# A change to a kernel

A Trainium2 kernel in raw Bass. Each change is traced through the code before it is run; then its result is given, and at the end why.

## The inputs

From the reference program:

~~~python
kernel_name = 'mk_xattn_ffn_d1_seqx_r8_88a702'
~~~

The reference program's inputs, by name, type and shape:

~~~text
x: float32 [1, 1024, 128]
ctx_1024: float32 [1, 6404, 128]
L0_xattn_Wq: float32 [128, 128]
L0_xattn_bq: float32 [128]
L0_xattn_Wk: float32 [128, 128]
L0_xattn_bk: float32 [128]
L0_xattn_Wv: float32 [128, 128]
L0_xattn_bv: float32 [128]
L0_xattn_Wo: float32 [128, 128]
L0_xattn_bo: float32 [128]
L0_ffn_ln1_w: float32 [128]
L0_ffn_ln1_b: float32 [128]
L0_ffn_ln2_w: float32 [128]
L0_ffn_ln2_b: float32 [128]
L0_ffn_Wqkv: float32 [128, 384]
L0_ffn_bqkv: float32 [384]
L0_ffn_Wo: float32 [128, 128]
L0_ffn_bo: float32 [128]
L0_ffn_gate_W: float32 [128, 8]
L0_ffn_fc1_w: float32 [8, 512, 128]
L0_ffn_fc1_b: float32 [8, 512]
L0_ffn_fc2_w: float32 [8, 128, 512]
L0_ffn_fc2_b: float32 [8, 128]
~~~

## The kernel

This version passes the check below. Parts that the changes do not touch are left out, as marked.

~~~python
from contextlib import ExitStack
import numpy as np
import concourse.bass as bass
from concourse import mybir
F32 = mybir.dt.float32
BF16 = mybir.dt.bfloat16
F32R = mybir.dt.float32r
U32 = mybir.dt.uint32
I32 = mybir.dt.int32
ALU = mybir.AluOpType
ACT = mybir.ActivationFunctionType
AX = mybir.AxisListType
P = 128
D = 128
H, HD = 16, 8
N = 1024
NB = N // P
SK = 6404
KT = SK // P
TAIL = SK - KT * P
HG = 4
NG = H // HG
QH = 512
NHALF = N // QH
UNITS = NG * NHALF
QB = QH // P
PAIRS = HG // 2
SPLIT = 2
TERMS = SPLIT * SPLIT * HD
MROWS = 3
ROWS = TERMS + MROWS
PARTS = 3
PROD = PARTS * PARTS * HD
ROWS1 = 96
ROWS2 = ROWS1 + PARTS
SKP = KT * P + 32
VC = HD + 1
STEP = 3
CW = 512
CHUNKS = -(-SK // CW)
KRING = 6
VG = -(-KT // 4)
E, F, FC = 8, 512, 4
SCALE = float(np.float32(1.0) / np.sqrt(np.float32(HD)))
EPS = 1e-5
TILES = HG * QB
SLOTS = 2
AHEAD = 2
SPU = 1 + HG * KT
APU = 1 + KT
LAG = 3
LAST = UNITS - 1
cwidth = lambda c: min(CW, SK - c * CW)
def order1():
    key_pieces = lambda c: [("kp", c, 0), ("kp", c, 1), ("k", c)]
    items = [("ln", 0), ("nx", 0)] + key_pieces(0) + [("xt", 0), ("kl", 0)] + key_pieces(1) + [("q", 0), ("ql", 0)]
    items += [("kl", 1)] + key_pieces(2) + [("kl", 2)] + key_pieces(3) + [("kl", 3)]
    halves = {(1, 6): ("ln", 1), (2, 4): ("nx", 1), (2, 7): ("xt", 1), (3, 1): ("q", 1), (3, 4): ("ql", 1)}
    slot = lambda u, i, x: [(w, u, i) + divmod(x, PAIRS) for w in ("hi", "lo")]
    for c in range(CHUNKS):
        tiles = min(4, KT - 4 * c)
# ... lines 62 to 71 left out
    items += [("parts", 0), ("vt", 0)]
    side = [(u, i, x) for u in range(1, UNITS) for i in range(CHUNKS) for x in range(QB * PAIRS)]
    held = []
    def take(weight):
        got = []
        while side and weight > 0:
            u, i, x = side.pop(0)
            got += slot(u, i, x)
            weight -= 1 if i < CHUNKS - 1 else 0.5
# ... lines 81 to 84 left out
            if (i, x) == (0, 2):
                held.append(("rows", u - 1))
        return got
    items += take(3) + [held.pop()] + take(2 * LAG - 3)
    for u in range(UNITS):
        for kt in range(KT):
            a, b = take(1), take(1)
            before = ("values",) + ((u, kt - 1) if kt else (u - 1, KT - 1))
            if u == LAST:
                early = EARLY_MAXIMA.get(kt, [])
                items += [("pair", u, kt, 0)] + early[:1] + [("pair", u, kt, 1)] + early[1:] + held
                items += [before + (x,) for x in ((2,) if kt else (0, 1))]
            else:
                items += [("score", u, kt, 0)] + a[:1] + [("score", u, kt, 1)] + a[1:]
                if kt or u:
                    items.append(before + (0,))
                items += [("score", u, kt, 2)] + b[:1] + [("score", u, kt, 3)] + b[1:] + held
                if kt or u:
                    items.append(before + (1,))
            held.clear()
            if u and kt == 0:
                items.append(("end", u - 1))
            if kt == 0:
                items.append(("tail", u))
            if u and kt == 1:
                held.append(("out", u - 1))
            if u == UNITS - 1 and kt in WAY_AT:
                items.append(("way", WAY_AT.index(kt)))
    return items + [("values", LAST, KT - 1, 2), ("end", LAST), ("out", LAST)]
WAY_AT = (3, 4, 11, 12)
EARLY_FROM = 20
def early_maxima():
    tiles = []
    for g in range(NG):
        slots = [("m0", g, (qb, t)) for qb in range(QB) for t in range(PAIRS)]
        tiles += [slots[0:2]] + [[x] for x in slots[2:]]
        tiles[-1].append(("m0parts", g))
        if g == 1:
            tiles.insert(len(tiles) - len(slots) + 2, [("m0rows", 0)])
    assert EARLY_FROM + len(tiles) <= KT
    return {EARLY_FROM + k: x for k, x in enumerate(tiles)}
EARLY_MAXIMA = early_maxima()
M0 = [x for kt in EARLY_MAXIMA for x in EARLY_MAXIMA[kt] if x[0] != "m0parts"]
M0_USE = {x: n for n, x in enumerate(M0)}
ITEMS1 = order1()
SLOTTED1 = [x for x in ITEMS1 if x[0] in ("hi", "rows", "out")]
USE1 = {x: n for n, x in enumerate(SLOTTED1)}
maxima_use = lambda u: USE1["rows", u]
output_use = lambda u: USE1["out", u]
PROJ = [({"kp": "k", "vp": "v"}.get(x[0], x[0]), x[1]) for x in ITEMS1
        if x[0] in ("vt", "nx", "xt") or x[0] in ("kp", "vp") and x[2] == 0]
PROJ_USE = {x: n for n, x in enumerate(PROJ)}
score_bank = lambda n: 4 + n % 3
PAIR_SLOTS = ((2, 4), (4, 6))
pair_slot = lambda kt, t: slice(*PAIR_SLOTS[(PAIRS * kt + t) % 2])
pair_exps = lambda p: SPU * LAST + 2 * (p + 1) + (p >= PAIRS)
TAIL_BANK = 6
EARLY = (6, 7, 4, 5, 6, 7)
proj_bank = lambda x: (EARLY + (6, 7))[min(PROJ_USE[x], len(EARLY) + PROJ_USE[x] % 2)]
USES0 = CHUNKS * QB * PAIRS
use_bank = lambda n: 2 * (n % 3 if n < USES0 else n % SLOTS)
def unit2(u):
    half, g = divmod(u, NG)
    return g, half
def kts2(half):
    return (half + 1) * QB
def slots2(half):
    return [(qb, t, c) for qb in range(QB) for t in range(PAIRS) for c in range(half + 1)]
def width2(half, qb, c):
    return ((qb + 1) * P, True) if c == half else (QH, False)
def cols2(half, kt):
    return max(0, kt - half * QB) * P
POST_PORTS = (0, 1, 3, 4, 6, 7)
WAY_PORTS = (0, 1, 4, 5, 6)
POST_AT = (1, 4, 7, 11, 14, 18, 23, 26)
def order2():
    HANDOVER = 200
    pe = lambda columns, passes=1: passes * columns / 1.8
    vector = lambda columns: 65 + columns / 0.96
    scalar = lambda columns: 50 + columns / 1.2
    side = [("rows", u, 0) for u in range(1, NG)]
    for u in range(NG, UNITS):
        side += [("max", u, x) for x in slots2(u // NG)]
        if u > NG:
            side.insert(len(side) - len(slots2(u // NG)) + AHEAD, ("rows", u - 1, 0))
    side.append(("rows", UNITS - 1, 0))
    main = [(w, u, x) for u in range(UNITS) for kt in range(kts2(u // NG) + 1)
            for w, x in ([("score", (kt, t)) for t in range(PAIRS)] if kt < kts2(u // NG) else [])
            + ([("values", kt - 1)] if kt else [])]
    way = [(0, 1800), (2500, 2000), (6000, 3500), (10500, 3500), (15500, 700), (18000, 1500), (20500, 2100)]
    staging = 16000
    items, now, dve, act = [], 0.0, 0.0, 0.0
    slot, scores = [0.0, 0.0], [0.0] * 3
    ready, exps, oa, outs = {("rows", 0): 0.0}, {}, {}, []
    ready.update({("parts", u): 0.0 for u in range(NG)})
    post = [(10000, 1500), (14000, 2000), (20000, 3500), (26000, 1500), (30000, 3000), (36000, 4500),
            (42000, 800), (46000, 800)]
    stage = post_stage = 0
    post_start = None
    while side or main:
        if post_start is not None and post_stage < len(post) and now >= post_start + post[post_stage][0]:
            items.append(("post", post_stage, 0))
            if post_stage in POST_PORTS:
                now = max(now, slot[0]) + 900
            dve = max(dve, now) + post[post_stage][1]
            if post_stage in POST_PORTS:
                slot = [slot[1], dve + HANDOVER]
            post_stage += 1
            continue
        if stage < len(way) and now >= way[stage][0]:
            items.append(("way", stage, 0))
            if stage in WAY_PORTS:
                now = max(now, slot[0]) + 900
            dve = max(dve, now) + way[stage][1]
            if stage in WAY_PORTS:
                slot = [slot[1], dve + HANDOVER]
            stage += 1
            continue
        starts = []
        free = slot[0]
        if outs and main[:1] != [] and oa[outs[0]] <= now or outs and not main:
            starts.append((max(now, free, oa[outs[0]]) - 1, 0, ("out", outs[0], 0)))
        if side and not (side[0][0] == "rows" and side[0][1] < NG and main and main[0][1] < side[0][1] - 1):
            w, u, t = side[0]
            after = ready["parts", u] if w == "rows" else 0.0
            if u == NG and w == "max" and t == (0, 0, 0):
                after = way[-1][0] + staging
            starts.append((max(now, free, after), 1, side[0]))
        if main:
            w, u, x = main[0]
            half = u // NG
            if w == "score" and ("rows", u) in ready:
                starts.append((max(now, scores[0], ready["rows", u]), 2, main[0]))
            if w == "values":
                starts.append((max(now, exps[u, x]), 2, main[0]))
        start, _, item = min(starts)
        items.append(item)
        w, u, x = item
        half = u // NG
        start = max(start, now)
        if w in ("max", "rows", "out"):
            if w == "max":
                w0, diagonal = width2(half, x[0], x[2])
                now = start + 60 + pe(w0)
                now += 300 * diagonal
                dve = max(dve, now + HANDOVER) + vector(2 * w0)
                if x == slots2(half)[-1]:
                    ready["parts", u] = dve + 1500
            if w == "rows":
                now = start + pe(QH, 2)
                dve = max(dve, now + HANDOVER) + vector(2 * QH)
                act = max(act, now + HANDOVER) + scalar(2 * QH)
                ready["rows", u] = max(act, dve) + HANDOVER
            if w == "out":
# ... lines 239 to 241 left out
                if u == NG - 1:
                    assert stage == len(way)
                    post_start = now
            slot = [slot[1], (max(dve, act) if w == "rows" else dve) + HANDOVER]
            if w != "out":
                side.pop(0)
        else:
            main.pop(0)
# ... lines 250 to 256 left out
            else:
                now = start + pe(columns, 4) + 60
                if x == kts2(half) - 1:
                    act = max(act, now + HANDOVER) + scalar(QH)
                    oa[u] = act + HANDOVER
                    outs.append(u)
    return items + [("out", u, 0) for u in outs]
ITEMS2 = order2()
SLOTTED2 = [x for x in ITEMS2 if x[0] in ("max", "rows", "out") or x[0] == "post" and x[1] in POST_PORTS
            or x[0] == "way" and x[1] in WAY_PORTS]
USE2 = {x: n for n, x in enumerate(SLOTTED2)}
def build(nc, A):
    ctx = ExitStack()
    with ctx:
        def sb(name, shape, dt=F32):
            return ctx.enter_context(nc.sbuf_tensor(name, shape, dt))
        def sem(name):
            return ctx.enter_context(nc.semaphore(name))
        ps = ctx.enter_context(nc.psum_tensor("ps", [P, 8, 512], F32))
        ACC = 7
        way0 = 2 * (output_use(UNITS - 2) % SLOTS)
        assert way0 == 0
        kparts = nc.dram_tensor("kparts", [SPLIT, P, SK], F32, kind="Internal").ap()
        qparts = nc.dram_tensor("qparts", [SPLIT, P, N], F32, kind="Internal").ap()
        k2parts = nc.dram_tensor("k2parts", [SPLIT, P, N], F32, kind="Internal").ap()
        q2parts = nc.dram_tensor("q2parts", [SPLIT, P, N], F32, kind="Internal").ap()
        def shared(*tensors):
            with ExitStack() as held:
                return [held.enter_context(nc.sbuf_tensor(*t)) for t in tensors]
        FLAT = 2 * PAIRS * SK * 2
# ... lines 287 to 302 left out
        TK = sb("TK", [P, NG, PAIRS, P], F32R)
        Vf = sb("Vf", [P, KT * H * VC + 32])
        V = Vf[:, 0:KT * H * VC].rearrange("p (t h c) -> p t h c", t=KT, h=H)
        V2 = V[:, 0:NB, :, :]
        VTAIL = sb("VTAIL", [P, NG, P])
        qf, q3 = shared(("qf", [P, N], F32), ("q3", [P, SPLIT, N], F32R))
        PR = sb("PR", [P, STEP, HG, QH])
        PRf = PR[:, :, :, :].rearrange("k a h q -> k (a h q)")
        PTAIL = sb("PTAIL", [P, QH])
        OA = sb("OA", [P, QH])
        OX = sb("OX", [P, NB, D])
        X = sb("X", [P, NB, D])
        Z = sb("Z", [P, NB, D])
        NX = sb("NX", [P, NB, D])
        XT = sb("XT", [P, N])
        PM = sb("PM", [P, HG, QB, CHUNKS])
# ... lines 319 to 324 left out
        RD = sb("RD", [P, QB, HG])
# ... lines 326 to 355 left out
        def split_place(half, k):
            base = w0 if half else 2 * H * QH
            a = base + 2 * k * (1 + SPLIT) * QH
            return (flat[:, a:a + 2 * QH].bitcast(F32),
                    flat[:, a + 2 * QH:a + 2 * (1 + SPLIT) * QH].bitcast(F32R).rearrange("p (j n) -> p j n", j=SPLIT))
        splits = [[split_place(half, k) for k in range(2)] for half in range(NHALF)]
        half_blocks = [slice(half * QB, (half + 1) * QB) for half in range(NHALF)]
        ctx_in = [sem(f"ctx_in{c}") for c in range(CHUNKS)]
        names = """x_in0 x_in1 wkv_in wq_in wv_in ident_in const_in late_in q3stored keys_in0 keys_in1 qu_in0 qu_in1 qu_in2 tk_in
            k_proj k_h k_l v_proj v_out ones_set key_ones q_zero ln_var ln_sqrt xn_ready xt_psum xt_ready q_proj q_f32 q_h
            q_l p1_ready p1_free max_parts shift_rows shift2_rows s_ready exp_done av_done acc_copied
            warm_set chain y_ready nx_ready nxt_psum nxt_ready v2_proj ot_psum ot_ready
            x_added qk_proj qk_f32 q2_h q2_l k2_h k2_l fixed2 m0_ready m0_free m0_parts causal v2_out q2stored k2stored q2_in0
            q2_in1 k2_in0 k2_in1 moe_in swapped_in n2_ready gate_d gate_e dg_ready post_psum post_read h_psum h_gelu
            g_psum h_gated h_used yt_copied yo_psum out_ready out_done""".split()
        S = {n: sem(n) for n in names}
# ... lines 372 to 385 left out
        for k in WAY_PORTS:
            n = BASE1 + USE2["way", k, 0]
            ways[1][k] = ((2 * (n % 2), 2 * (n % 2) + 1), S["p1_ready"], n + 1, S["p1_free"], n + 1)
        PORTS = [[], []]
# ... lines 390 to 394 left out
        def queries_out(eng, half):
            eng.wait_ge(S["q_l"], half + 1)
            q = slice(half * QH, (half + 1) * QH)
            eng.dma_start(qparts[:, :, q].rearrange("j p n -> p j n"), q3[:, :, q].bitcast(F32))\
               .then_inc(S["q3stored"], 16)
            eng.wait_ge(S["q3stored"], 16 * (half + 1))
        def queries_in(eng, u):
            g, half = divmod(u, NHALF)
            for i in range(SPLIT):
                src = qparts[i, g * HG * HD:(g + 1) * HG * HD, half * QH:(half + 1) * QH]\
                    .rearrange("(t r d) n -> r d t n", t=PAIRS, d=HD)
                for j in range(SPLIT):
                    for r in range(2):
                        row = 64 * r + (SPLIT * j + i) * HD
                        eng.dma_start(QU[row:row + HD, u % 3, :, :].bitcast(F32), src[r]).then_inc(qu_in[u % 3], 16)
# ... lines 410 to 412 left out
            def put(dst, src, s):
                sp.dma_start(dst, src).then_inc(s, 16)
# ... lines 415 to 428 left out
            def stage_keys(g, a, w, s):
                for j in range(SPLIT):
                    src = kparts[j, g * HG * HD:(g + 1) * HG * HD, a:a + w]\
                        .rearrange("(t r d) n -> r d t n", t=PAIRS, d=HD)
                    for i in range(SPLIT):
                        for r in range(2):
                            row = 64 * r + (SPLIT * j + i) * HD
                            put(keys[g % 2][row:row + HD, :, a:a + w].bitcast(F32), src[r], s)
            def stage_tail():
                for j in range(SPLIT):
                    src = kparts[j, :, KT * P:SK].rearrange("(g t r d) n -> t r d g n", g=NG, t=PAIRS, d=HD)
                    for i in range(SPLIT):
                        for h in range(HG):
                            t, r = divmod(h, 2)
                            row = 64 * r + (SPLIT * j + i) * HD
                            put(TK[row:row + HD, :, t, 32 * h:32 * h + TAIL].bitcast(F32), src[t, r], S["tk_in"])
            def store_keys(c):
                sp.wait_ge(S["k_l"], c + 1)
                a, w = c * CW, cwidth(c)
                put(kparts[:, :, a:a + w].rearrange("j p n -> p j n"), K3[:, c % KRING, :, 0:w].bitcast(F32), kstored[c % KRING])
            def first_stage(c):
                sp.wait_ge(kstored[c % KRING], 16 * (c // KRING + 1))
                stage_keys(0, c * CW, cwidth(c), first_keys[c])
# ... lines 452 to 508 left out
        def _(pool):
# ... lines 510 to 539 left out
            def fixed_rows(dst, value):
                for r in range(2):
                    for t in range(0, H // 2, 2):
                        pool.memset(dst[64 * r + TERMS:64 * r + 64, t:t + 2, :].bitcast(F32), value)\
                            .then_inc(S["fixed2"], 1)
            pool.wait_ge(S["av_done"], APU * (UNITS - 2))
            fixed_rows(Q20, 0.0)
# ... lines 547 to 551 left out
            fixed_rows(K21, 1.0)
            pool.wait_ge(S["fixed2"], 32)
            for what, u, x in ITEMS2:
                if what != "score" or x[1] != PAIRS - 1:
# ... lines 556 to 566 left out
        def _(act):
            def ln_sqrt(n, blocks=slice(0, NB)):
                act.wait_ge(S["ln_var"], n)
                act.activation(sd[:, blocks], ve[:, blocks], ACT.Sqrt).then_inc(S["ln_sqrt"], 1)
            def exp_tile(n, dst, src):
                act.wait_ge(S["s_ready"], n + 1)
                act.activation(dst, src, ACT.Exp).then_inc(S["exp_done"], 1)
# ... lines 574 to 640 left out
            def post(k, half):
                if k == 5:
                    act.wait_ge(S["gate_d"], half + 1)
                    act.activation(gts[:, 1, half_blocks[half]], gts[:, 0, half_blocks[half]], ACT.Exp)\
                       .then_inc(S["gate_e"], 1)
            for what, u, x in ITEMS2:
                if what == "way":
                    if u == 5:
                        for k, t in enumerate(("q2", "k2")):
# ... lines 650 to 689 left out
        def _(dve):
            chained = [0]
            maxima_out = [0]
            def link(ins):
                chained[0] += 1
                ins.then_inc(S["chain"], 1)
                dve.wait_ge(S["chain"], chained[0])
            variances = [0]
            def layernorm_statistics(src, blocks=slice(0, NB)):
                bs = range(blocks.start, blocks.stop)
                for b in bs:
                    i = dve.bn_stats(st[:, b, :], src[:, b, :])
                link(i)
                for b in bs:
                    i = dve.bn_aggr(mv[:, b, :], st[:, b, :])
                link(i)
                dve.tensor_scalar(ve[:, blocks], mv[:, blocks, 1], EPS, None, ALU.add).then_inc(S["ln_var"], 1)
                variances[0] += 1
                dve.wait_ge(S["ln_var"], variances[0])
            def refine(r, t, v):
                link(dve.tensor_tensor(t, r, r, ALU.mult))
                link(dve.tensor_tensor(t, t, v, ALU.mult))
                link(dve.tensor_scalar(t, t, -0.5, 1.5, ALU.mult, ALU.add))
                link(dve.tensor_tensor(r, r, t, ALU.mult))
            def layernorm_rows(src, dst, last, blocks=slice(0, NB), root=None):
                bs = range(blocks.start, blocks.stop)
                v, r, t = ve[:, blocks], rs[:, blocks], nt[:, blocks]
                if root is not None:
                    dve.wait_ge(S["ln_sqrt"], root)
                    link(dve.reciprocal(r, sd[:, blocks]))
                else:
                    link(dve.tensor_scalar(t.bitcast(I32), v.bitcast(I32), 1, None, ALU.logical_shift_right))
                    link(dve.tensor_scalar(r.bitcast(I32), t.bitcast(I32), -1.0, 1597463007.0, ALU.mult, ALU.add))
                    refine(r, t, v)
                    refine(r, t, v)
                refine(r, t, v)
                for b in bs:
                    i = dve.tensor_scalar(dst[:, b, :], src[:, b, :], mv[:, b, 0:1], rs[:, b:b + 1],
                                          ALU.subtract, ALU.mult)
                last(i)
            def over_rows(dst, in0, row, op, blocks=slice(0, NB)):
                n = blocks.stop - blocks.start
                return dve.tensor_tensor(dst[:, blocks, :], in0[:, blocks, :],
                                         row[:, None, :].to_broadcast([P, n, D]), op)
            def three_parts(dst):
                for part in range(PARTS - 1):
                    link(dve.tensor_copy(dst[:, :, :, part], C32[:, :, :]))
                    link(dve.tensor_tensor(C32[:, :, :], C32[:, :, :], dst[:, :, :, part], ALU.subtract))
                return dve.tensor_copy(dst[:, :, :, PARTS - 1], C32[:, :, :])
            def negated_maxima_parts(partial):
                link(dve.tensor_reduce(C32[:, :, :], partial, AX.X, ALU.max, negate=True))
                three_parts(C3).then_inc(S["max_parts"], 1)
                maxima_out[0] += 1
                dve.wait_ge(S["max_parts"], maxima_out[0])
            def normalise(g, half, bank, n):
                dve.wait_ge(S["p1_ready"], n)
                t = ps[:, bank, :].rearrange("p (b h c) -> p b h c", b=QB, c=32)
                link(dve.reciprocal(RD[:, :, :], t[:, :, :, HD]))
                o = OX[:, half * QB:(half + 1) * QB, g * HG * HD:(g + 1) * HG * HD]
                dve.tensor_tensor(o.rearrange("p b (h d) -> p b h d", d=HD), t[:, :, :, 0:HD],
                                  RD[:, :, :, None].to_broadcast([P, QB, HG, HD]), ALU.mult)\
                   .then_inc(S["p1_free"], 1)
            v2b = rows["bv2"][:, :].rearrange("p (h d) -> p h d", d=HD)
            def way(half):
                port = ways[half]
                n = output_use(UNITS - 2 + half)
                normalise(NG - 1, half, 2 * (n % 2), n + 1)
                dve.wait_ge(S["p1_free"], n + 1)
                blocks = half_blocks[half]
                columns = slice(half * QH, (half + 1) * QH)
                over_rows(OX, OX, rows["bv"], ALU.add, blocks).then_inc(S["nx_ready"], 1)
                over_rows(X, X, rows["bo"], ALU.add, blocks).then_inc(S["nx_ready"], 1)
                bank, ready, count, read, freed = port[0]
                dve.wait_ge(ready, count)
                dve.tensor_copy(XT[:, columns], ps[:, bank[0], :]).then_inc(read, 1)
                yield
                bank, ready, count, read, freed = port[1]
                dve.wait_ge(S["nx_ready"], 3 * half + 2)
                dve.wait_ge(ready, count)
                xs = X[:, blocks, :].rearrange("p b d -> p (b d)")
                dve.tensor_tensor(xs, xs, ps[:, bank[0], :], ALU.add).then_inc(read, 1)
                dve.wait_ge(read, freed)
                layernorm_statistics(X, blocks)
                yield
                layernorm_rows(X, Z, link, blocks)
                layernorm_statistics(Z, blocks)
                yield
                layernorm_rows(Z, NX, link, blocks)
                link(over_rows(NX, NX, rows["l1w"], ALU.mult, blocks))
                over_rows(NX, NX, rows["l1b"], ALU.add, blocks).then_inc(S["nx_ready"], 1)
                yield
                bank, ready, count, read, freed = port[4]
                dve.wait_ge(ready, count)
                dve.tensor_copy(XT[:, columns], ps[:, bank[0], :]).then_inc(read, 1)
                yield
                (fq, qparts2), (fk, kparts2) = splits[half]
                bank, ready, count, read, freed = port[5]
                dve.wait_ge(ready, count)
                dve.tensor_scalar(fq, ps[:, bank[0], :], cols[:, 2:3], SCALE, ALU.add, ALU.mult)
                dve.tensor_scalar(fk, ps[:, bank[1], :], cols[:, 3:4], None, ALU.add).then_inc(read, 1)
                if half == 0:
                    dve.wait_ge(read, freed)
                    for t, f, parts in (("q2", fq, qparts2), ("k2", fk, kparts2)):
                        dve.tensor_copy(parts[:, 0, :], f).then_inc(S[t + "_h"], 1)
                else:
                    yield
                for t, f, parts in (("q2", fq, qparts2), ("k2", fk, kparts2)):
                    dve.wait_ge(S[t + "_h"], half + 1)
                    dve.tensor_tensor(parts[:, 1, :], f, parts[:, 0, :].bitcast(F32), ALU.subtract).then_inc(S[t + "_l"], 1)
                bank, ready, count, read, freed = port[6]
                dve.wait_ge(ready, count)
                dve.wait_ge(S["av_done"], APU * (UNITS - 1) + (half + 1) * QB)
                dve.tensor_tensor(V2[:, blocks, :, 0:HD], ps[:, bank[0], :].rearrange("p (t h d) -> p t h d", t=QB, d=HD),
                                  v2b[:, None, :, :].to_broadcast([P, QB, H, HD]), ALU.add).then_inc(read, 1)
                yield
            second = way(1)
            dve.memset(exp_warm[:, :], 1.0).then_inc(S["warm_set"], 1)
            dve.wait_ge(S["wkv_in"], 32)
            for item in ITEMS1:
                what, u = item[:2]
                if what == "ln":
                    dve.wait_ge(x_in[u], 16)
                    layernorm_statistics(X, half_blocks[u])
                if what == "nx":
                    layernorm_rows(X, NX, lambda i: i.then_inc(S["xn_ready"], 1), half_blocks[u], u + 1)
                if what == "xt":
                    dve.wait_ge(S["xt_psum"], u + 1)
                    dve.tensor_copy(XT[:, u * QH:(u + 1) * QH], ps[:, proj_bank(("nx", u)), :]).then_inc(S["xt_ready"], 1)
                if what == "q":
                    q = slice(u * QH, (u + 1) * QH)
                    dve.wait_ge(S["q_proj"], u + 1)
                    dve.tensor_scalar(qf[:, q], ps[:, proj_bank(("xt", u)), :], cols[:, 0:1], SCALE,
                                      ALU.add, ALU.mult).then_inc(S["q_f32"], 1)
                if what == "ql":
# ... lines 824 to 870 left out
                if what == "out" and u == UNITS - 2:
                    dve.wait_ge(S["late_in"], 16 * 17)
                    for _ in way(0):
                        pass
            def post(half):
                ports = iter(PORTS[half])
                blocks = half_blocks[half]
                columns = slice(half * QH, (half + 1) * QH)
                def port():
                    bank, ready, n, read, count = next(ports)
                    dve.wait_ge(ready, n)
                    return bank, read, count
                link(over_rows(Z, Z, rows["bo2"], ALU.add, blocks))
                bank, read, _ = port()
                dve.tensor_copy(XT[:, columns], ps[:, bank, :]).then_inc(read, 1)
                yield
                bank, read, count = port()
                zs = Z[:, blocks, :].rearrange("p b d -> p (b d)")
                dve.tensor_tensor(zs, zs, ps[:, bank, :], ALU.add).then_inc(read, 1)
                dve.wait_ge(read, count)
                layernorm_statistics(Z, blocks)
                yield
                layernorm_rows(Z, NX, link, blocks)
                link(over_rows(NX, NX, rows["l2w"], ALU.mult, blocks))
                over_rows(NX, NX, rows["l2b"], ALU.add, blocks).then_inc(S["n2_ready"], 1)
                yield
                bank, read, _ = port()
                dve.tensor_copy(XT[:, columns], ps[:, bank, :]).then_inc(read, 1)
                link(dve.tensor_tensor(X[:, blocks, :], X[:, blocks, :], Z[:, blocks, :], ALU.add))
                yield
                bank, read, count = port()
                dve.tensor_copy(dgr[:, blocks, :], ps[:, bank, 0:QB * E].rearrange("p (b e) -> p b e", e=E))\
                   .then_inc(read, 1)
                dve.wait_ge(read, count)
                bs = range(blocks.start, blocks.stop)
                for b in bs:
                    i = dve.max(top[:, b, :], dgr[:, b, :])
                link(i)
                for b in bs:
                    i = dve.max_index(topi[:, b, :], top[:, b, :], dgr[:, b, :])
                link(i)
                dve.tensor_tensor(gts[:, 0, blocks], top[:, blocks, 1], top[:, blocks, 0], ALU.subtract)\
                   .then_inc(S["gate_d"], 1)
                link(dve.tensor_copy(topf[:, blocks, :], topi[:, blocks, 0:2]))
                yield
                dve.wait_ge(S["gate_e"], half + 1)
                link(dve.tensor_scalar(gts[:, 2, blocks], gts[:, 1, blocks], 1.0, None, ALU.add))
                link(dve.reciprocal(gts[:, 2, blocks], gts[:, 2, blocks]))
                link(dve.tensor_tensor(gts[:, 3, blocks], gts[:, 1, blocks], gts[:, 2, blocks], ALU.mult))
                for r in range(2):
                    for b in bs:
                        i = dve.tensor_scalar(dg[:, r, b, :], iota[:, :], topf[:, b, r:r + 1],
                                              gts[:, 2 + r, b:b + 1], ALU.is_equal, ALU.mult)
                link(i)
                link(dve.tensor_tensor(dg[:, 0, blocks, :], dg[:, 0, blocks, :], dg[:, 1, blocks, :], ALU.add))
                link(dve.tensor_copy(dg3[:, blocks, 0, :], dg[:, 0, blocks, :]))
                link(dve.tensor_tensor(dgr[:, blocks, :], dg[:, 0, blocks, :], dg3[:, blocks, 0, :], ALU.subtract))
                link(dve.tensor_copy(dg3[:, blocks, 1, :], dgr[:, blocks, :]))
                dve.tensor_tensor(dg3[:, blocks, 2, :], dgr[:, blocks, :], dg3[:, blocks, 1, :], ALU.subtract)\
                   .then_inc(S["dg_ready"], 1)
                yield
                bank, read, _ = port()
                dve.tensor_copy(gT[:, columns], ps[0:E, bank, :]).then_inc(read, 1)
                yield
                bank, read, _ = port()
                dve.tensor_copy(gT3[:, columns], ps[0:PARTS * E, bank, 0:QH // 2].bitcast(BF16)).then_inc(read, 1)
                yield
            post0, post1 = post(0), post(1)
            for what, u, t in ITEMS2:
                if what == "way":
                    next(second)
                if what == "post":
                    next(post0)
                if what not in ("max", "rows", "out"):
                    continue
                g, half = unit2(u)
                n = BASE1 + USE2[what, u, t]
                bank = 2 * (n % 2)
                if what == "max":
                    qb, pair, c = t
                    w, _ = width2(half, qb, c)
                    dve.wait_ge(S["p1_ready"], n + 1)
                    dve.tensor_reduce(PM2[:, 2 * pair:2 * pair + 2, qb, c], ps[:, bank:bank + 2, 0:w], AX.X, ALU.max)\
                       .then_inc(S["p1_free"], 1)
                    if t == slots2(half)[-1]:
                        dve.wait_ge(S["p1_free"], n + 1)
                        negated_maxima_parts(PM2[:, :, :, :])
                if what == "rows":
                    dve.wait_ge(S["p1_ready"], n + 1)
                    dve.tensor_copy(q2s[half][64 + TERMS:64 + ROWS, PAIRS * g:PAIRS * (g + 1), :],
                                    ps[64 + TERMS:64 + ROWS, bank:bank + 2, :]).then_inc(S["p1_free"], 1)
                if what == "out":
                    normalise(g, half, bank, n + 1)
            for m in range(NHALF * E * FC):
                if m in POST_AT:
                    next(post1)
                dve.wait_ge(S["h_gelu"], m + 1)
                dve.wait_ge(S["g_psum"], m // FC + 1)
                if m >= 4:
                    dve.wait_ge(S["h_used"], m - 3)
                dve.tensor_tensor(PRf[:, (4 + m % 4) * QH:(5 + m % 4) * QH],
                                  PRf[:, (m % 4) * QH:(m % 4 + 1) * QH],
                                  ps[:, 4 + (m // FC) % 2, :], ALU.mult).then_inc(S["h_gated"], 1)
            for half in range(NHALF):
                dve.wait_ge(S["yo_psum"], half + 1)
                xs = X[:, half * QB:(half + 1) * QB, :].rearrange("p b d -> p (b d)")
                os = NX[:, half * QB:(half + 1) * QB, :].rearrange("p b d -> p (b d)")
                dve.tensor_tensor(os, xs, ps[:, half, :], ALU.add).then_inc(S["out_ready"], 1)
        @block.tensor
        def _(pe):
            def proj_free(item):
                n = PROJ_USE[item]
                back = 4 if n < len(EARLY) else 2
                if n < back:
                    return
                what, u = PROJ[n - back]
                s, count = {"k": ("k_l", u + 1), "v": ("v_out", u + 1), "vt": ("v_out", VG + HG),
                            "nx": ("xt_ready", u + 1), "xt": ("q_f32", u + 1)}[what]
                pe.wait_ge(S[s], count)
            def fill(n):
                back = 3 if n < USES0 else SLOTS
                if n >= back:
                    pe.wait_ge(S["p1_free"], n - back + 1)
                    if n - SLOTS < BASE1 and SLOTTED1[n - SLOTS][0] == "rows":
                        pe.wait_ge(S["shift_rows"], SLOTTED1[n - SLOTS][1] + 1)
            def max_half(u, n, i, qb, t, r):
                g = u // NHALF
                row = slice(64 * r, 64 * r + 64)
                return pe.matmul(ps[:, use_bank(n) + r, 0:cwidth(i)], QU[row, u % 3, t, qb * P:(qb + 1) * P],
                                 keys[g % 2][row, t, i * CW:i * CW + cwidth(i)], start=True, stop=True,
                                 tile_position=(64 * r, 0))
            def score_tile(u, kt, h):
                n = SPU * u + (h if kt == 0 else 1 + HG * kt + h)
                if n >= 3:
                    pe.wait_ge(S["exp_done"], n - 2)
                t, r = divmod(h, 2)
                row = slice(64 * r, 64 * r + 64)
                pe.matmul(ps[:, score_bank(n), :], keys[(u // NHALF) % 2][row, t, kt * P:(kt + 1) * P],
                          QU[row, u % 3, t, :], start=True, stop=True, tile_position=(64 * r, 0))\
                  .then_inc(S["s_ready"], 1)
            def score_pair(u, kt, t):
                p = PAIRS * kt + t
                if p == 1:
                    pe.wait_ge(S["exp_done"], SPU * u)
                if p >= 2:
                    pe.wait_ge(S["exp_done"], pair_exps(p - 2))
                for r in range(2):
                    row = slice(64 * r, 64 * r + 64)
                    pe.matmul(ps[:, pair_slot(kt, t).start + r, :], keys[(u // NHALF) % 2][row, t, kt * P:(kt + 1) * P],
                              QU[row, u % 3, t, :], start=True, stop=True, tile_position=(64 * r, 0))\
                      .then_inc(S["s_ready"], 1)
            def tail_tile(u):
                n = SPU * u + HG
                pe.wait_ge(S["exp_done"], SPU * u if u == LAST else n - 2)
                for t in range(PAIRS):
                    i = pe.matmul(ps[:, TAIL_BANK if u == LAST else score_bank(n), :], TK[:, u // NHALF, t, :], QU[:, u % 3, t, :],
                                  start=(t == 0), stop=(t == PAIRS - 1))
                i.then_inc(S["s_ready"], 1)
# ... lines 1029 to 1041 left out
            def pair_rows(bank, parts):
                for h in range(HG):
                    t, r = divmod(h, 2)
                    for b in range(QB):
                        i = pe.matmul(ps[64 * r + TERMS:64 * r + ROWS, bank + t, b * P:(b + 1) * P],
                                      parts[:, h, b, :], identb[:, :], start=True, stop=True,
                                      tile_position=(0, 64 * r + TERMS))
                return i
            def output_blocks(n, bank, copies):
                pe.wait_ge(S["acc_copied"], copies)
                fill(n)
                for b in range(QB):
                    i = pe.transpose(ps[:, bank, b * P:(b + 1) * P], OA[:, b * P:(b + 1) * P], ident[:, :])
                i.then_inc(S["p1_ready"], 1)
            def mask_pair(bank, w):
                for part in range(2):
                    for r in (1, 0):
                        row = slice(64 * r, 64 * r + 64)
                        eye, mask = (identb, maskq) if part == 0 else (swapped[:, 0, :], swapped[:, 1, :])
                        i = pe.matmul(ps[:, bank + r, w - P:w], eye[row, :], mask[row, :], start=False, stop=True,
                                      skip_group_check=True, tile_position=(64 * r, 0))
                return i
            def transpose_output(half):
                if half == 0:
                    pe.wait_ge(S["late_in"], 16 * 17)
                pe.wait_ge(S["nx_ready"], 3 * half + 1)
                bank, ready = ways[half][0][:2]
                for b in range(QB):
                    i = pe.transpose(ps[:, bank[0], b * P:(b + 1) * P], OX[:, half * QB + b, :], ident[:, :])
                i.then_inc(ready, 1)
            def project_output(half):
                pe.wait_ge(*ways[half][0][3:])
                bank, ready = ways[half][1][:2]
                for b in range(QB):
                    t = half * QB + b
                    i = pe.matmul(ps[:, bank[0], b * D:(b + 1) * D], XT[:, t * P:(t + 1) * P], wo[:, :],
                                  start=True, stop=True)
                i.then_inc(ready, 1)
            def transpose_normalised(half):
                pe.wait_ge(S["nx_ready"], 3 * half + 3)
                bank, ready = ways[half][4][:2]
                for b in range(QB):
                    i = pe.transpose(ps[:, bank[0], b * P:(b + 1) * P], NX[:, half * QB + b, :], ident[:, :])
                i.then_inc(ready, 1)
            def project_queries_keys(half):
                pe.wait_ge(*ways[half][4][3:])
                columns = slice(half * QH, (half + 1) * QH)
                bank, ready = ways[half][5][:2]
                pe.matmul(ps[:, bank[0], :], wqkv[:, 0:D], XT[:, columns], start=True, stop=True)
                pe.matmul(ps[:, bank[1], :], wqkv[:, D:2 * D], XT[:, columns], start=True, stop=True).then_inc(ready, 1)
            def project_values(half):
                bank, ready = ways[half][6][:2]
                for b in range(QB):
                    t = half * QB + b
                    i = pe.matmul(ps[:, bank[0], b * D:(b + 1) * D], XT[:, t * P:(t + 1) * P], wqkv[:, 2 * D:3 * D],
                                  start=True, stop=True)
                i.then_inc(ready, 1)
            ON_THE_WAY = (transpose_output, project_output, transpose_normalised, project_queries_keys, project_values)
            pe.wait_ge(S["wkv_in"], 32)
            for item in ITEMS1:
# ... lines 1102 to 1172 left out
                if what == "m0":
                    qb, t = item[2]
                    n = M0_USE[item]
                    if n == 0:
                        for k in ("q2_in0", "k2_in0"):
                            pe.wait_ge(S[k], 16 * 8)
                        pe.wait_ge(S["fixed2"], 16)
                        pe.wait_ge(S["swapped_in"], 16 * 4)
                        pe.wait_ge(*ways[0][5][3:])
# ... lines 1182 to 1209 left out
                        pe.wait_ge(S["tk_in"], 16 * 16)
                    tail_tile(u)
                if what == "values":
                    values(u, *item[2:])
                if what == "end":
                    pe.matmul(ps[:, ACC, :], VTAIL[:, u // NHALF, :], PTAIL[:, :], start=False, stop=True,
                              skip_group_check=True).then_inc(S["av_done"], 1)
                if what == "out":
                    n = USE1[item]
                    output_blocks(n, 2 * (n % 2), u + 1)
                if what == "way":
                    ON_THE_WAY[u](0)
                    if u == 3:
                        project_values(0)
            def post(p, half):
                bank, ready = PORTS[half][p][:2]
                if p == 0:
                    pe.wait_ge(S["p1_free"], BASE1 + USE2["out", NG * (half + 1) - 1, 0] + 1)
                else:
                    pe.wait_ge(PORTS[half][p - 1][3], PORTS[half][p - 1][4])
                if p == 2:
                    pe.wait_ge(S["n2_ready"], half + 1)
                if p == 4:
                    pe.wait_ge(S["dg_ready"], half + 1)
                for b in range(QB):
                    t = half * QB + b
                    rows128, xt = slice(b * P, (b + 1) * P), XT[:, t * P:(t + 1) * P]
                    if p == 0:
                        i = pe.transpose(ps[:, bank, rows128], OX[:, t, :], ident[:, :])
                    if p == 1:
                        i = pe.matmul(ps[:, bank, rows128], xt, wo2[:, :], start=True, stop=True)
                    if p == 2:
                        i = pe.transpose(ps[:, bank, rows128], NX[:, t, :], ident[:, :])
                    if p == 3:
                        i = pe.matmul(ps[:, bank, b * E:(b + 1) * E], xt, gw[:, :], start=True, stop=True)
                    if p == 4:
                        i = pe.transpose(ps[0:E, bank, rows128], dg[:, 0, t, :], ident[:, :])
                    if p == 5:
                        i = pe.transpose(ps[0:PARTS * E, bank, b * P // 2:(b + 1) * P // 2].bitcast(BF16),
                                         dg3[:, t, :, :].rearrange("p j e -> p (j e)"), identb[:, :])
                i.then_inc(ready, 1)
            def slot_free(what, u, x):
                n = USE2[what, u, x]
                fill(BASE1 + n)
                if n >= 2 and SLOTTED2[n - 2][0] == "rows":
                    pe.wait_ge(S["shift2_rows"], SLOTTED2[n - 2][1] + 1)
            pe.wait_ge(S["m0_free"], len(M0))
            for what, u, x in ITEMS2:
                if what == "way":
                    if u in WAY_PORTS:
                        slot_free(what, u, x)
                        ON_THE_WAY[WAY_PORTS.index(u)](1)
                    continue
                if what == "post":
                    if u in POST_PORTS:
                        slot_free(what, u, x)
                        post(POST_PORTS.index(u), 0)
                    continue
                g, half = unit2(u)
                if (what, u, x) == ("max", NG, (0, 0, 0)):
                    pe.wait_ge(*ways[1][6][3:])
                    for t in ("q2_in1", "k2_in1"):
                        pe.wait_ge(S[t], 16 * 8)
                    pe.wait_ge(S["fixed2"], 32)
                if (what, u, x) in USE2:
                    n = BASE1 + USE2[what, u, x]
                    bank = 2 * (n % 2)
                    if n - BASE1 >= 2 and SLOTTED2[n - BASE1 - 2][0] == "rows":
                        pe.wait_ge(S["shift2_rows"], SLOTTED2[n - BASE1 - 2][1] + 1)
                if what == "max":
                    qb, t, c = x
                    w, diagonal = width2(half, qb, c)
                    fill(n)
                    for r in (1, 0):
                        row = slice(64 * r, 64 * r + 64)
                        i = pe.matmul(ps[:, bank + r, 0:w], q2s[half][row, PAIRS * g + t, qb * P:(qb + 1) * P],
                                      k2s[c][row, PAIRS * g + t, 0:w], start=True, stop=True,
                                      tile_position=(64 * r, 0))
                    if diagonal:
                        i = mask_pair(bank, w)
                    i.then_inc(S["p1_ready"], 1)
                if what == "rows":
                    if u < NG:
                        pe.wait_ge(S["m0_parts"], u + 1)
                    else:
                        pe.wait_ge(S["max_parts"], UNITS + u - NG + 1)
                    fill(n)
                    pair_rows(bank, C30[:, u] if u < NG else C3).then_inc(S["p1_ready"], 1)
                if what == "out":
                    output_blocks(n, bank, UNITS + u + 1)
                if what == "score":
                    kt, t = x
                    c0 = cols2(half, kt)
                    if kt == 0 and t == 0:
                        pe.wait_ge(S["shift2_rows"], u + 1)
                        if u:
                            pe.wait_ge(S["p1_free"], BASE1 + USE2["rows", u, 0] + 1)
                    k0 = kt % QB * P
                    for r in range(2):
                        n = SBASE2[u] + HG * kt + 2 * t + r
                        pe.wait_ge(S["exp_done"], n - 2)
                        row = slice(64 * r, 64 * r + 64)
                        pe.matmul(ps[:, score_bank(n), c0:QH], k2s[kt // QB][row, PAIRS * g + t, k0:k0 + P],
                                  q2s[half][row, PAIRS * g + t, c0:QH], start=True, stop=True, tile_position=(64 * r, 0))\
                          .then_inc(S["s_ready"], 1)
                if what == "values":
                    a = ABASE2[u] + x
                    c0 = cols2(half, x)
                    pe.wait_ge(S["exp_done"], SBASE2[u] + HG * (x + 1))
                    if x >= half * QB:
                        pe.wait_ge(S["causal"], QB * u + x - half * QB + 1)
                    if x == 0:
                        pe.wait_ge(S["acc_copied"], UNITS + u)
                    for h in range(HG):
                        v0 = (x * H + g * HG + h) * VC
                        i = pe.matmul(ps[32 * h:32 * h + 32, ACC, c0:QH], Vf[:, v0:v0 + 32],
                                      PR[:, a % STEP, h, c0:QH], start=(x == 0), stop=(x == kts2(half) - 1),
                                      skip_group_check=True, tile_position=(0, 32 * h))
                    i.then_inc(S["av_done"], 1)
            def up(m):
                half, e, c = m // (E * FC), (m // FC) % E, m % FC
                if m >= 4:
                    pe.wait_ge(S["h_gelu"], m - 3)
                pe.matmul(ps[:, m % 4, :], fc1[:, e, c * P:(c + 1) * P], XT[:, half * QH:(half + 1) * QH],
                          start=True, stop=True).then_inc(S["h_psum"], 1)
            def gate(k):
                half, e = divmod(k, E)
                if e == 0:
                    pe.wait_ge(*PORTS[half][-1][3:])
                if k >= 2:
                    pe.wait_ge(S["h_gated"], FC * (k - 1))
                pe.matmul(ps[:, 4 + k % 2, :], sel[:, e, :], gT3[:, half * QH:(half + 1) * QH],
                          start=True, stop=True).then_inc(S["g_psum"], 1)
# ... lines 1343 to 1347 left out
            MM = NHALF * E * FC
# ... lines 1349 to 1371 left out
def kernel(**inputs):
# ... lines 1373 to 1376 left out
    bf = ml_dtypes.bfloat16
    f = lambda n: a["L0_ffn_" + n]
    xa = lambda n: a["L0_xattn_" + n]
    col = lambda v: v.reshape(D, 1)
    row = lambda v: v.reshape(1, D)
    padrows = np.zeros((ROWS2 - PROD, SKP), bf)
    padrows[ROWS1 - PROD:, :SK] = 1
# ... lines 1384 to 1388 left out
    arrays = {
# ... lines 1390 to 1400 left out
        "iota": np.tile(np.arange(E, dtype=np.float32), (P, 1)), "sel": sel,
# ... lines 1402 to 1405 left out
    dram = {n: nc.dram_tensor("in_" + n, v.shape, mybir.dt.from_np(v.dtype), kind="ExternalInput").ap()
            for n, v in arrays.items()}
    dram["out"] = nc.dram_tensor("out", (1, N, D), F32, kind="ExternalOutput").ap()
    build(nc, dram)
    r = run_bass_kernel_spmd(nc, [{"in_" + n: v for n, v in arrays.items()}], core_ids=[0])
    return r.results[0]["out"]
~~~

## The check

Each version is built for the chip and then run in the instruction-level simulator with its race detector on. The run must end, and the outputs must be finite and agree with the reference within bounds. A version can fail by a data race, a semaphore race, a deadlock, NaN or inf, wrong values, a read of memory that it has not written, or a refusal by the build. The simulator fills memory that was never written with NaN and refuses most reads of bytes that still belong to an earlier tile.

## Change 1, to the kernel above

~~~diff
--- before.py
+++ after.py
@@ -150,6 +150,8 @@
     return (half + 1) * QB
 def slots2(half):
     return [(qb, t, c) for qb in range(QB) for t in range(PAIRS) for c in range(half + 1)]
+def own_keys_last(slots):
+    return sorted(slots, key=lambda x: x[2])
 def width2(half, qb, c):
     return ((qb + 1) * P, True) if c == half else (QH, False)
 def cols2(half, kt):
@@ -164,15 +166,15 @@
     scalar = lambda columns: 50 + columns / 1.2
     side = [("rows", u, 0) for u in range(1, NG)]
     for u in range(NG, UNITS):
-        side += [("max", u, x) for x in slots2(u // NG)]
+        side += [("max", u, x) for x in (own_keys_last(slots2(1)) if u == NG else slots2(1))]
         if u > NG:
             side.insert(len(side) - len(slots2(u // NG)) + AHEAD, ("rows", u - 1, 0))
     side.append(("rows", UNITS - 1, 0))
     main = [(w, u, x) for u in range(UNITS) for kt in range(kts2(u // NG) + 1)
             for w, x in ([("score", (kt, t)) for t in range(PAIRS)] if kt < kts2(u // NG) else [])
             + ([("values", kt - 1)] if kt else [])]
-    way = [(0, 1800), (2500, 2000), (6000, 3500), (10500, 3500), (15500, 700), (18000, 1500), (20500, 2100)]
-    staging = 16000
+    way = [(1500, 1400), (3300, 2900), (5500, 5400), (10800, 5200), (16900, 700), (18400, 1500), (20000, 2100)]
+    staging = 11500
     items, now, dve, act = [], 0.0, 0.0, 0.0
     slot, scores = [0.0, 0.0], [0.0] * 3
     ready, exps, oa, outs = {("rows", 0): 0.0}, {}, {}, []
@@ -759,6 +761,7 @@
                 columns = slice(half * QH, (half + 1) * QH)
                 over_rows(OX, OX, rows["bv"], ALU.add, blocks).then_inc(S["nx_ready"], 1)
                 over_rows(X, X, rows["bo"], ALU.add, blocks).then_inc(S["nx_ready"], 1)
+                yield
                 bank, ready, count, read, freed = port[0]
                 dve.wait_ge(ready, count)
                 dve.tensor_copy(XT[:, columns], ps[:, bank[0], :]).then_inc(read, 1)
@@ -936,6 +939,7 @@
                 dve.tensor_copy(gT3[:, columns], ps[0:PARTS * E, bank, 0:QH // 2].bitcast(BF16)).then_inc(read, 1)
                 yield
             post0, post1 = post(0), post(1)
+            next(second)
             for what, u, t in ITEMS2:
                 if what == "way":
                     next(second)
@@ -1268,8 +1272,10 @@
                 g, half = unit2(u)
                 if (what, u, x) == ("max", NG, (0, 0, 0)):
                     pe.wait_ge(*ways[1][6][3:])
-                    for t in ("q2_in1", "k2_in1"):
-                        pe.wait_ge(S[t], 16 * 8)
+                    pe.wait_ge(S["q2_in1"], 16 * 8)
+                    pe.wait_ge(S["fixed2"], 24)
+                if (what, u, x) == ("max", NG, (0, 0, 1)):
+                    pe.wait_ge(S["k2_in1"], 16 * 8)
                     pe.wait_ge(S["fixed2"], 32)
                 if (what, u, x) in USE2:
                     n = BASE1 + USE2[what, u, x]
~~~

### Trace

1. The diff, in order.
 - `own_keys_last` is new: it sorts max slots `(qb, t, c)` by `c`.
 - `order2`: the 16 slots of unit `NG` (4) are sorted so, and the other units use `slots2(1)`.
 - The planner tables `way` and `staging` change: stages now fall at 1500, 3300, 5500, 10800, 16900, 18400 and 20000, and staging is 11500.
 - DVE `way`: an added `yield` stands after the two `nx_ready` increments, before the port 0 copy to `XT`.
 - DVE: an added `next(second)` stands before the ITEMS2 loop.
 - PE: `("max", 4, (0,0,0))` now waits for `q2_in1` 128 and `fixed2` 24; `("max", 4, (0,0,1))` waits for `k2_in1` 128 and `fixed2` 32.

2. Sorted slots. Each `slots2(1)` has 4*2*2 = 16 entries. The sort is stable, so the order is (0,0,0), (0,1,0), (1,0,0) ... (3,1,0), then (0,0,1), (0,1,1) ... (3,1,1). First is (0,0,0) and last is (3,1,1), the same ends as before. `slots2(u // NG)` equals `slots2(1)` for u = 4..7. Do DVE's end test `t == slots2(half)[-1]` and the planner's `x == slots2(half)[-1]` still fire last? Both name (3,1,1), after all sixteen `PM2` writes. The reduce before parts is covered by `dve.wait_ge(S["p1_free"], n + 1)`. Rows 4 is inserted at `len(side) - 16 + 2` while unit 5 is appended, so it still follows all of unit 4.

3. Operands of the eight c = 0 slots. They read `q2s[1][row, t, qb*P...]` and `k2s[0][row, t, 0:512]`; `width2(1, qb, 0)` gives (512, False), so no mask is added. Query half 1 arrives by DMA, and the printed wait asks for the full 16*8. Key half 0 was waited for at `n == 0` of `m0` by `q2_in0`, `k2_in0` and `fixed2` 16, on the same engine. `k2s[1]` is first read at (0,0,1), the first c = 1 item, directly after its waits. Scores of unit 4 need rows 4, later still.

4. Does `fixed2` 24 cover Q21? One `fixed_rows` gives 2 * 4 = 8 increments, so four calls give 32. Printed: the first call is `Q20`, the last `K21`. Lines 547 to 551 are left out. The half-0 wait in `m0` is 16 and reads both Q20 and K20, so the second call has to be K20 for that wait to hold, which leaves Q21 third: 17 to 24. All increments come from the Pool queue, and the Trainium skill (GPSIMD reference) says an instruction completes when all eight cores have drained; its caution that cores can run ahead into the next instruction does not let a later memset count before a core has passed the earlier one. 24 means three calls are complete.

5. Yields in the generator. For half 1 they stand after: the bias adds (new), port 0, port 1 with statistics, Z, NX, port 4, the port 5 else-branch, port 6. That is eight. The calls are one `next(second)` before the loop and seven for `way` stages 0..6, so eight: no StopIteration. Stage k handles port k for k = 0, 1, 4, 5, 6, matching `WAY_PORTS`. `for _ in way(0)` exhausts the generator, so one more yield there changes nothing.

6. Why the early `next`, and is the order of `p1_free` kept? `normalise` waits for `p1_ready` n+1 with n = `output_use(7)`, the last item of ITEMS1, so n = BASE1-1 if BASE1 counts SLOTTED1. PE issues `output_blocks` for it before ITEMS2. DVE then raises `p1_free` to BASE1 before anything of ITEMS2. Way stage 0 now starts at 1500, so scores and perhaps rows 1 come ahead of it. Use BASE1 needs `p1_free` BASE1-1, use BASE1+1 needs BASE1: both are given before DVE enters the loop. Without the early call a leading rows item would have taken the wrong count; with it the order matches the slots. PE's wait on `m0_free` rests on DVE work in ITEMS1, so no cycle.

7. `nx_ready`: way(0) makes 3; the early part makes 4 and 5. `transpose_output(1)` waits for 4, port 1 waits for 5 before adding into `X`. `OX` half 1 is written before the increment of 4, behind `dve.wait_ge(S["p1_free"], n + 1)`. `RD` is shared between normalise calls on DVE: a later `out` writes it after `link`-style waits and after the explicit wait for this use. `post(0)` transposes `OX` half 0 only, disjoint blocks.

8. Ports and banks. `ways[1][k]` is computed from `USE2["way", k, 0]`, so banks 0/1 or 2/3 and counts n+1 follow the new order. PE calls `slot_free`, which fills at n-2 and waits for `shift2_rows` when that slot held rows. A rows slot just before way 0 is thus covered against ACT's read too.

9. Deadlock around stages 5 and 6? DVE writes `fq`, `fk` in stage 5; ACT's part sits at `what == "way"`, `u == 5`; DVE waits for `q2_h` 2 in stage 6. ACT reaches its part after exps of scores that stand earlier in ITEMS2, which PE issues without needing stage 6. PE then waits for port 6 by name at `max` 4, and through `fill` from the second slot after it on. The staging DMAs depend on `q2_l`/`k2_l`, increments of stage 6, and on no maximum of unit 4 in printed lines; `stage_half` is out.

10. Planner assertion `stage == len(way)` at out 3. One half-0 unit costs ACT 4*(200 + 1280/1.2) ≈ 5070 for exps, plus 477 and 903; four run to about 24000. Stage 6 at 20000 is earlier than the old 20500, so the assertion has margin. Post stages need 46000 after out 3, to about 70000. Unit 4 maxima may start at 31500; the half-1 units then need ACT 4 * 12700 ≈ 50800 on top of the maxima, ending past 95000, so all eight post stages are emitted.

11. V2 half 1 against values of unit 3. Values x = 3, head 15 reads Vf words 567 to 598, past 576, the start of block 4 that stage 6 writes. By the estimate of step 10, values (3,3) falls near 24000, after stage 6 at 20000 as well as at 20500; DVE's write takes about 2100. The printed waits of values are `exp_done`, `causal`, `acc_copied`; Pool and ACT lines that might carry the order are out. The move of 500 does not change which side the access falls on by this estimate, and no changed line removes a wait here. It stays a residual doubt, not a shown fault.

12. Weighing. Nothing printed fails. The riskiest new access is the read of `q2s[1]` rows with only 24 of `fixed2`, closed by `pe.wait_ge(S["fixed2"], 24)` with Q21 third of four calls; the moved key read is closed by the waits at (0,0,1). The residue is the V2 spill and reliance on planner order. The forecast is that the version passes.

Verdict before the run: it passes the check (chance of passing: 83 in 100).

### Result

The version passed the check. It also gave the right result on a Trainium2 chip.

## Why change 1 passed

A near version failed with a data race:

~~~text
RaceCondition: Single-core race (core 0)
READ(OX) without proper synchronization with prior op WRITE(OX) which is DVE instruction #1087, but this READ is only synchronized with DVE instructions through #1086.
Prior Instruction I-6963 : DVE TensorTensor wait:S[chain]>=117 out=[dt.float32@OX_set+608:[[1024, 128], [128, 4], [1, 32]]] in=[dt.float32@ps_set+1024:[[4096, 128], [32, 16], [1, 8]], dt.float32@RD_set:[[16, 128], [1, 16], [0, 8]]] op=AluOpType.mult  update:S[p1_free]++1
[cut]
~~~

From that version to this one:

~~~diff
--- before.py
+++ after.py
@@ -762,4 +762,5 @@
                 over_rows(OX, OX, rows["bv"], ALU.add, blocks).then_inc(S["nx_ready"], 1)
                 over_rows(X, X, rows["bo"], ALU.add, blocks).then_inc(S["nx_ready"], 1)
+                yield
                 bank, ready, count, read, freed = port[0]
                 dve.wait_ge(ready, count)
@@ -939,4 +940,5 @@
                 yield
             post0, post1 = post(0), post(1)
+            next(second)
             for what, u, t in ITEMS2:
                 if what == "way":
~~~

The fragile place is `normalise` for output use n = `output_use(7)`, followed by `dve.wait_ge(S["p1_free"], n + 1)` and the bias add that reads `OX`. That count proves `normalise` complete only if no later slot has raised `p1_free` first.

The planner moves way stage 0 from 0 to 1500, so a rows item can come before it. PE may fill that slot, because `fill` reaches back two uses. DVE's rows copy would then raise the count to n + 1, and the later wait would already be met before `normalise` wrote.

The near version's message fits this. The write at `OX_set+608` is 512 + 96, which is half 1 and g = 3. It is instruction #1087 and updates `p1_free`, while the reader is synchronized only through #1086. The reader is likely the DVE `over_rows(OX, OX, rows["bv"], ...)`; the message does not name it.

`next(second)` runs `normalise` before any ITEMS2 slot. The new `yield` ends that early part before the port 0 wait. The call without the yield was not run.

The deciding rule is in the code: a count on one shared semaphore proves an instruction only when that count cannot be reached without the instruction's own increment or another that can only come after the instruction has completed. The Trainium skill (VectorE: DVE Perf Modes) adds that the DRAIN does not make a same-engine read after a write safe.

The trace in hindsight. The forecast was right. Step 6 decided it: a leading rows item would take `normalise`'s count, and the early call restores slot order. Step 7 then needs that order for its `p1_free` wait.

A figure is false. Step 10: "four run to about 24000". Its own terms give 4 × (5067 + 477) + 3 × 903 ≈ 24,900, since the planner takes `("rows", 0)` as ready at the start. The margin over 20000 only grows.

Step 4's call order rested on left-out lines 547 to 551, step 9 on `stage_half`, and step 6 on BASE1, whose definition is not printed. The pass settles these orders for this schedule in the simulator. Step 11's V2 doubt was not reported there, and the right chip result did not expose it.

To carry over. When a schedule change lets new slots come before an instruction that waits on its own increment of a shared counting semaphore, check that no later slot can supply that count first. On VectorE, program order alone does not protect the read that follows.
